# A change to a kernel

A Trainium2 kernel in raw Bass. Each change is traced through the code before it is run; then its result is given, and at the end why.

## The inputs

The reference program's inputs, by name, type and shape:

~~~text
dense_ctx: float32 [2048, 16]
ids: int32 [2048, 39]
tbl_0: float32 [1000, 32]
tbl_1: float32 [125000, 32]
tbl_2: float32 [12500, 32]
tbl_3: float32 [1250, 32]
tbl_4: float32 [1000, 32]
tbl_5: float32 [1250, 32]
tbl_6: float32 [125000, 32]
tbl_7: float32 [125000, 32]
tbl_8: float32 [1250, 32]
tbl_9: float32 [1250, 32]
tbl_10: float32 [1000, 32]
tbl_11: float32 [125000, 32]
tbl_12: float32 [1250, 32]
tbl_13: float32 [1000, 32]
tbl_14: float32 [125000, 32]
tbl_15: float32 [125000, 32]
tbl_16: float32 [1000, 32]
tbl_17: float32 [125000, 32]
tbl_18: float32 [1250, 32]
tbl_19: float32 [12500, 32]
tbl_20: float32 [1250, 32]
tbl_21: float32 [1250, 32]
tbl_22: float32 [1250, 32]
tbl_23: float32 [12500, 32]
tbl_24: float32 [12500, 32]
tbl_25: float32 [1250, 32]
tbl_26: float32 [1000, 32]
tbl_27: float32 [1250, 32]
tbl_28: float32 [1000, 32]
tbl_29: float32 [1000, 32]
tbl_30: float32 [12500, 32]
tbl_31: float32 [1250, 32]
tbl_32: float32 [12500, 32]
tbl_33: float32 [1250, 32]
tbl_34: float32 [1000, 32]
tbl_35: float32 [1000, 32]
tbl_36: float32 [1000, 32]
tbl_37: float32 [1250, 32]
tbl_38: float32 [1250, 32]
W_top1: float32 [208, 512]
b_top1: float32 [512]
W_top2: float32 [512, 256]
b_top2: float32 [256]
W_top3: float32 [256, 1]
L0_rec_W1: float32 [1521, 128]
L0_rec_W2: float32 [2496, 128]
~~~

## The kernel

This version passes the check below. Parts that the changes do not touch are left out, as marked.

~~~python
# ... lines 1 to 3 stand in the diff
F32 = mybir.dt.float32
BF16 = mybir.dt.bfloat16
I16 = mybir.dt.int16
I32 = mybir.dt.int32
ALU = mybir.AluOpType
ACT = mybir.ActivationFunctionType
P = 128
F = 39
D = 32
Q = 4
HID = 64
HALF_HID = HID // 2
FIN1 = 64
CONV2 = 128
B = 2048
TILES = B // P
CHUNKS = 2 * TILES
PAIRS = TILES // 2
PLACES = 32
HALF = PLACES // 2
SAMPLES = HALF * Q
SLICE = HALF * D
COLS = Q * SLICE
THIRDS = 3
ROWS = THIRDS * F
# ... lines 29 to 36 stand in the diff
F1A = -(-F // 4)
F1B = -(-TOP // 4)
F1 = F1A + F1B
GS = HID + F
GM = 2 * F
GROUPS = [3, 3, 2]
SPREAD = 2 * sum(GROUPS[:2])
DENSE = 16
PARTS = [slice(0, 19), slice(19, 32), slice(32, F)]
HOT = [26, 28, 29, 34, 35, 36]
N_HOT = len(HOT)
HOT_ROWS = 1000
HOT_P = 125
HOT_C = HOT_ROWS // HOT_P
HOT_TILES = TILES - 1
HOT_IDS = HOT_TILES * P
# ... lines 53 to 59 stand in the diff
ROTATION = [(0, 0, 0), (1, 2, 5), (4, 10, 12), (15, 19, 18)]
LEFT, = set(range(1, F // 2 + 1)) - {min((ROTATION[v][g] - ROTATION[u][g]) % F, (ROTATION[u][g] - ROTATION[v][g]) % F)
                                     for u, v in PRODUCTS if v < 4 for g in range(THIRDS)}
ROTATION.append((0, LEFT))
COPIES = len(ROTATION)
AGAIN = max(r for rs in ROTATION for r in rs)
XROWS = F + AGAIN
BANKS = 2
# ... lines 68 to 74 stand in the diff
SPILL_AT = [LOAD_ORDER[1], LOAD_ORDER[3], LOAD_ORDER[4]]
def hot_ids_of(n):
# ... lines 77 to 84 stand in the diff
        def sem(name):
            return ctx.enter_context(nc.semaphore(name))
        ids_tile = [sb(f"ids_tile{u}", [P, F], I32) for u in range(2)]
        emb = [sb(f"emb{u}", [P, F * D], F32) for u in range(NEMB)]
        turned = sb("turned", [P, 2, PLACES, GS], F32)
        gst = [turned[:, u] for u in range(2)]
        copies = sb("copies", [P, 2 * COPIES - 1, COLS], F32)
        x_copy = [[copies[0:ROWS, 4 * s + u if u < 4 else 8, :] for s in range(2 if u < 4 else 1)] for u in range(COPIES)]
        blocks = sb("blocks", [P, 2 * RING, SLICE], F32)
        xdiag = sb("xdiag", [P, HALF, GM], F32)
# ... lines 95 to 141 stand in the diff
                    for n, place in enumerate(HOT_PLACE)]
        hot_in = act2[0:N_HOT * TILES, 0, :].bitcast(I32)
        hot_narrow = act2[0:N_HOT * TILES, 1, :].bitcast(I16)[:, 0:P]
        hot_sum = act1[:, :, :].rearrange("p a b -> p (a b)")[:, 0:HOT_TILES * D].rearrange(
            "p (b t d) -> p b t d", b=HOT_BANKS, d=D)
        hidden = ctx.enter_context(nc.psum_tensor("hidden", [P, 2, BANKS, 512], F32))
        sums = ctx.enter_context(nc.psum_tensor("sums", [P, 4, 512], F32))
        gram = sums[:, 0:2, :]
        fin = sums[:, 2, :]
        misc = sums[:, 3, :]
        fin_conv2 = fin[:, 0:P]
        fin_final1 = fin[:, P:2 * P]
        outs2 = fin[:, 2 * P:4 * P].rearrange("p (m b) -> p m b", m=T2 // P)
# ... lines 155 to 161 stand in the diff
        hot_loaded = sem("hot_loaded")
        hot_index_loaded = [sem(f"hot_index_loaded{n}") for n in range(N_HOT)]
        hot_split = sem("hot_split")
        ones_ready = sem("ones_ready")
        hot_summed = sem("hot_summed")
        hot_copied = sem("hot_copied")
        hot_added = sem("hot_added")
# ... lines 169 to 186 stand in the diff
        copied = [[sem(f"copied{u}_{s}") for s in range(len(x_copy[u]))] for u in range(COPIES)]
        multiplied = sem("multiplied")
        hid_pairs = sem("hid_pairs")
# ... lines 190 to 198 left out
        l1_done = sem("l1_done")
        l1_act = sem("l1_act")
        l2_done = sem("l2_done")
# ... lines 202 to 215 stand in the diff
        SPILLS = 2 * len(PARTS) - 1
        N_GROUPS = len(GROUPS)
        PAIRS_A_CHUNK = STEPS * BANKS
        PAIRS_A_TILE = 2 * PAIRS_A_CHUNK
        GATHERS = F - N_HOT
# ... lines 221 to 224 left out
        def gram_places(k, chunk, j):
            n = GROUPS[j] * Q
            col = k % 2 * HALF * Q + 2 * sum(GROUPS[:j]) * Q + k // 2 * P
            group = hidden[:, j] if chunk == CHUNKS - 1 and j < 2 else gram
            return slice(col, col + 2 * n), group[:, :, 0:n * F].rearrange("p u (b i) -> p i u b", i=F)
        def late(chunk, j):
            return chunk == CHUNKS - 1 or chunk == CHUNKS - 2 and j == N_GROUPS - 1
        def gathers(tile, s):
            part = PARTS[s]
            each = len([f for f in range(part.start, part.stop) if f not in HOT])
            first = len([f for f in range(part.start, part.stop) if f not in HOT[:N_FIRST]])
            return each * (tile // 2 + 1) + (first - each if tile % 2 == 0 else 0)
        def loads_done(u, tile, k):
            return 16 * len(ROTATION[u]) * (tile + 1 if len(x_copy[u]) == 2 else 2 * tile + k + 1)
        @block.sync
# ... lines 240 to 282 stand in the diff
                             ).then_inc(ids_loaded[u], 16)
            def spill(p, u, some=range(len(PARTS))):
                tile = 2 * p + u
                if since(tile, 2) and 0 in some:
                    for v in range(COPIES):
                        for k in range(2):
                            if k or len(x_copy[v]) == 2:
# ... lines 290 to 297 stand in the diff
                            sp.wait_ge(placed, tile)
                        else:
                            sp.wait_ge(first_placed, N_FIRST)
                    if s == len(PARTS) - 1:
                        sp.wait_ge(spilled_first[u], 16 * 2 * (p + 1))
                        sp.dma_start(xt[u, F:F + AGAIN, :, :].rearrange("f h n -> (f h n)").rearrange("(a b) -> a b", a=16),
                                     xt[u, 0:AGAIN, :, :].rearrange("f h n -> (f h n)").rearrange("(a b) -> a b", a=16)
                                     ).then_inc(spilled[u], 16)
                    for h in range(2):
                        sp.dma_start(
                            xt[u, part, h, :].rearrange("f (s d) -> s f d", d=D),
                            emb[u][h::2, part.start * D:part.stop * D].rearrange("s (f d) -> s f d", d=D),
                        ).then_inc(spilled[u] if s else spilled_first[u], 16)
                if tile + 2 < TILES and len(PARTS) - 1 in some:
                    next_ids(p, u)
            def load_copies(p, u, k):
                chunk = 4 * p + 2 * u + k
# ... lines 315 to 321 stand in the diff
                        sp.wait_ge(multiplied, pairs_done(chunk - ahead, COPY_USES[v][-1], BANKS - 1))
                    elif v == 4:
                        sp.wait_ge(cleared, 3)
                    else:
                        sp.wait_ge(hot_summed, HOT_DONE[chunk])
# ... lines 327 to 342 stand in the diff
            def look_up(u, first=False, during=None):
                at = 0
                for f in range(F):
                    if f in (HOT[:N_FIRST] if first else HOT):
# ... lines 347 to 352 left out
                    s = [part.start <= f < part.stop for part in PARTS].index(True)
                    pool.indirect_dma_start(
                        out=emb[u][:, f * D:(f + 1) * D], out_offset=None, in_=tables[f],
                        in_offset=bass.IndirectOffsetOnAxis(ap=ids_tile[u][:, f:f + 1], axis=0),
                    ).then_inc(gathered[u][s], 16)
            for u in range(2):
                pool.wait_ge(ids_loaded[u], 16)
                look_up(u, u == 0)
            for p in range(PAIRS - 1):
                for u in range(2):
                    pool.wait_ge(ids_loaded[u], 16 * (p + 2))
# ... lines 364 to 367 left out
        def _(pe):
            halves = (slice(0, 64), slice(64, 128))
            def hidden_step(k, chunk, t):
                if t == 0 and since(chunk, 2):
                    pe.wait_ge(hid_turned, 2 * chunk - 2)
                for bank in range(BANKS):
                    pe.wait_ge(multiplied, pairs_done(chunk, t, bank))
                    for c in range(2):
                        at = 2 * ((PAIRS_A_CHUNK * k + BANKS * t + bank) % RING) + c
                        mm = nc.tensor.matmul(hidden[64 * c:64 * c + 64, k % 2, bank, :],
                                              w_pairs[0:ROWS, t, bank * HALF_HID:bank * HALF_HID + HID],
                                              blocks[0:ROWS, at, :], start=(t == 0), stop=(t == LAST))
                    mm.then_inc(hid_pairs, 1)
# ... lines 381 to 386 stand in the diff
                into = gram
                if chunk == CHUNKS - 1 and j < 2:
                    into = hidden[:, j]
# ... lines 390 to 394 left out
                for r in range(2 * GROUPS[j]):
                    place = 2 * sum(GROUPS[:j]) + r
                    for half in range(2):
                        rows = slice(64 * half, 64 * half + 64)
                        mm = nc.tensor.matmul(into[0:GS, half, r * GM:(r + 1) * GM],
                                              gst[k // 2][rows, 2 * place + k % 2, :],
                                              xdiag[rows, place, :], start=True, stop=True)
                mm.then_inc(gram_filled, 1)
            def final_sums(tile, u, j):
# ... lines 404 to 412 left out
                for n in range(n_all * j // 3, n_all * (j + 1) // 3):
                    if n < FH:
                        for c in halves:
                            mm = nc.tensor.matmul(fin_conv2[c, :], w_fin2[:, n, c], gram2[:, n, cols],
                                                  start=(n == 0), stop=(n == FH - 1))
                    else:
                        h = n - FH
                        c = h % 2
                        mm = nc.tensor.matmul(fin_final1[64 * c:64 * c + 64, :], w_fin1[:, h, :],
                                              gram1[:, h, cols], start=(h < 2), stop=(h >= F1 - 2))
                if j == 2:
                    mm.then_inc(fin_done, 1)
            def layer1(tile):
                pe.wait_ge(fin_out, 3 * (tile + 1))
                if since(tile, 1):
                    pe.wait_ge(y_copied, tile)
                for m in range(T1 // P):
                    for c in halves:
# ... lines 431 to 437 stand in the diff
                pe.wait_ge(l1_act, tile + 1)
                for m in range(T2 // P):
                    for c in range(T1 // P):
                        for h in halves:
                            mm = nc.tensor.matmul(outs2[h, m, :], wt2[:, c, m * P:(m + 1) * P][:, h], act1[:, c, :],
                                                  start=(c == 0), stop=(c == T1 // P - 1))
                mm.then_inc(l2_done, 1)
            def layer3(tile):
                pe.wait_ge(l2_act, tile + 1)
                for c in range(T2 // P):
                    for h in halves:
# ... lines 449 to 467 stand in the diff
                if n == 0:
                    pe.wait_ge(hot_split, 2)
                pe.wait_ge(ones_ready, HOT_C * (n + 1))
                banks = hot_banks(n)
                skip = hot_ids_of(n) - HOT_IDS
                for t in range(HOT_TILES):
                    for c in range(HOT_C):
                        mm = nc.tensor.matmul(banks[:, t // BANK_TILES, t % BANK_TILES],
                                              hot_ones[n][:, c, skip + t * P:skip + (t + 1) * P],
                                              upper[:, :, n, c, :], start=(c == 0), stop=(c == HOT_C - 1))
                for c in range(HOT_C if skip else 0):
                    for s in range(3):
# ... lines 480 to 497 stand in the diff
                    for t in range(STEPS):
                        hidden_step(k, chunk, t)
                        if t in (2, 4, 6):
# ... lines 501 to 509 left out
                        if not first:
                            tile = 2 * p - 2 + k // 2
                            if k % 2 == 0 and t == 4:
                                layer1(tile)
                            if k % 2 == 0 and t == 6:
                                layer2(tile)
# ... lines 516 to 522 stand in the diff
            gram_group(3, CHUNKS - 1, 1)
            layer1(TILES - 2)
            gram_group(3, CHUNKS - 1, 2)
            layer2(TILES - 2)
            layer3(TILES - 2)
            for j in range(3):
# ... lines 529 to 536 stand in the diff
                if since(chunk, 1):
                    act.wait_ge(hid_turned, 2 * chunk - 1)
                for bank in range(BANKS):
                    act.wait_ge(hid_pairs, pairs_done(chunk, LAST, bank))
                    for c in range(2):
                        q, other = 2 * c + bank, 2 * c + 1 - bank
                        op = nc.scalar.activation(hid_high[32 * q:32 * q + 32, :],
                                                  hidden[32 * other:32 * other + 32, k % 2, bank, :], ACT.Copy)
                op.then_inc(hid_sorted, 1)
                act.wait_ge(hid_sorted, 2 * chunk + 1)
                for q in (1, 3):
                    rows = slice(32 * q, 32 * q + 32)
                    op = nc.scalar.activation(hidden[rows, k % 2, 0, :], hidden[rows, k % 2, 1, :], ACT.Copy)
                op.then_inc(hid_sorted, 1)
            def place(tile):
                rows = emb[tile % 2][:, :].rearrange("p (f d) -> p f d", d=D)
                for n in range(N_HOT):
                    if n and HOT[n] == HOT[n - 1] + 1:
# ... lines 555 to 558 left out
            def spread_x(k, tile, chunk, part):
# ... lines 560 to 565 left out
                if since(chunk, 1):
                    act.wait_ge(gram_filled, N_GROUPS * (chunk - 1) + 2 + part)
                for q in range(Q):
                    rows = slice(32 * q, 32 * q + 32)
# ... lines 570 to 573 left out
            def gram_copy(k, tile, chunk, j):
# ... lines 575 to 585 left out
                for c in range(4):
                    rows = slice(c * SLOT, (c + 1) * SLOT)
                    copy(gram1[rows, 0:len(range(c, F, 4))], slice(c, F, 4), slice(HID, HID + SLOT))
                    rows = slice(c * SLOT, c * SLOT + TOP)
                    copy(gram1[rows, F1A:F1A + len(range(c, TOP, 4))], slice(SLOT + c, F, 4),
                         slice(HID + SLOT, GS), last_copy=(c == 3))
            def fin_half_copy(tile):
                act.wait_ge(fin_done, tile + 1)
                nc.scalar.activation(fin_half[:, :], fin_final1[64:128, :], ACT.Copy).then_inc(fin_half_out, 1)
# ... lines 595 to 604 left out
            def pair_body(p, first):
                for k in range(4):
                    chunk, tile, done = 4 * p + k, 2 * p + k // 2, 2 * p - 2 + k // 2
                    for t in range(STEPS):
                        if t == LAST:
                            sort_hidden(k, chunk)
                            if chunk == CHUNKS - 1:
                                fin_half_copy(TILES - 2)
# ... lines 613 to 623 left out
                            spread_x(k, tile, chunk, t // 2 - 2)
            act.dma_start(row_number[:, :], hot_rows).then_inc(hot_loaded, 16)
# ... lines 626 to 642 stand in the diff
                    nc.scalar.activation(emb[0][:, HOT[n] * D:(HOT[n] + 1) * D], first_rows(n), ACT.Copy).then_inc(first_placed, 1)
                if n:
                    act.wait_ge(hot_ready, n)
                nc.scalar.activation(hot_sum, hot_banks(n)[:, :, :, 2, :], ACT.Copy).then_inc(hot_copied, 1)
            act.wait_ge(hot_ready, N_HOT)
# ... lines 648 to 654 stand in the diff
            gram_copy(3, TILES - 1, CHUNKS - 1, 1)
            gram_copy(3, TILES - 1, CHUNKS - 1, 2)
            fin_half_copy(TILES - 1)
            relu1(TILES - 1)
            relu2(TILES - 1)
        @block.vector
        def _(dve):
            def turn_x(p, u):
                tile = 2 * p + u
                for s, part in enumerate(PARTS):
                    dve.wait_ge(gathered[u][s], 16 * gathers(tile, s))
                if tile:
                    dve.wait_ge(placed, tile)
                else:
                    dve.wait_ge(first_placed, N_FIRST)
                if since(tile, 2):
                    dve.wait_ge(gram_filled, 2 * N_GROUPS * (tile - 1))
                nc.vector.transpose(gst[u][:, :, HID:GS].rearrange("p r f -> p f r"),
                                    emb[u][:, :].rearrange("p (f d) -> p f d", d=D)).then_inc(xt_ready, 1)
            def two_slices(tile, bank):
                return tile[:, :].rearrange("p (c b n) -> p c b n", c=2, b=BANKS)[:, :, bank, :]
            def multiply(p, k, t):
                chunk = 4 * p + k
                u, v = PRODUCTS[t]
                for w in (u, v):
                    if COPY_USES[w][0] == t:
                        dve.wait_ge(copied[w][k % len(x_copy[w])], loads_done(w, 2 * p + k // 2, k % 2))
# ... lines 682 to 695 left out
            def copy_gram2(chunk, j):
# ... lines 697 to 699 left out
                nc.vector.tensor_copy(gram2[HID:P, 0:FH - 1, cols].rearrange("p h (u b) -> p h u b", u=2),
                                      g[0:HID, 1:F:2]).then_inc(gram2_out, 1)
# ... lines 702 to 706 left out
            def turn_hidden(k, chunk):
                for high in (1, 0):
# ... lines 709 to 711 left out
                    source = hid_high[:, :] if high else hidden[:, k % 2, 0, :]
                    nc.vector.transpose(gst[k // 2][:, k % 2::2, high * HALF_HID:high * HALF_HID + HALF_HID],
                                        source.rearrange("p (r d) -> p r d", d=D)).then_inc(hid_turned, 1)
            def final_copy(tile):
                dve.wait_ge(fin_half_out, tile + 1)
                nc.vector.tensor_tensor(z_rest[0:FIN1, :], fin_final1[0:FIN1, :], fin_half[:, :],
                                        ALU.add).then_inc(fin_out, 1)
                nc.vector.tensor_scalar(z_conv2[:, :], fin_conv2, 1.0, None, ALU.mult).then_inc(fin_out, 1)
                at = tile % 4 * 32
                nc.vector.tensor_scalar(z_rest[FIN1:FIN1 + DENSE, :], dense_rows[at:at + DENSE, tile // 4, :],
                                        1.0, None, ALU.mult).then_inc(fin_out, 1)
            def y_copy(tile):
# ... lines 724 to 736 stand in the diff
            dve.wait_ge(hot_split, 1)
            nc.vector.tensor_tensor(hot_table[:, 2], hot_table[:, 1], flat[:, 1], ALU.subtract).then_inc(hot_split, 1)
            def indices_to_ones(n):
                dve.wait_ge(hot_index_loaded[n], 16)
                for c in range(HOT_C):
                    nc.vector.tensor_scalar(hot_ones[n][:, c, :], hot_index[n], row_number[0:HOT_P, c:c + 1], None,
                                            ALU.is_equal).then_inc(ones_ready, 1)
            def add_parts(n):
                dve.wait_ge(hot_copied, n + 1)
                banks = hot_banks(n)
                nc.vector.tensor_tensor(hot_sum, banks[:, :, :, 1, :], hot_sum, ALU.add).then_inc(hot_added, 1)
# ... lines 748 to 785 stand in the diff
                for k in range(4):
                    done = 2 * p - 2 + k // 2
                    for t in range(STEPS):
                        if t == 0 and (k or not first):
                            turn_hidden((k - 1) % 4, 4 * p + k - 1)
                        of, step = (k, t + AHEAD) if t + AHEAD < STEPS else (k + 1, t + AHEAD - STEPS)
                        if step == 0 and of % 2 == 0 and not (last_pair and of == 4):
                            turn_x(p + of // 4, of // 2 % 2)
# ... lines 794 to 796 left out
                            final_copy(done)
                        if t == 3 and k % 2 and not first:
# ... lines 799 to 808 stand in the diff
            pair_body(PAIRS - 1, False, True)
            copy_gram2(CHUNKS - 2, N_GROUPS - 1)
            turn_hidden(3, CHUNKS - 1)
            final_copy(TILES - 2)
            copy_gram2(CHUNKS - 1, 0)
            copy_gram2(CHUNKS - 1, 1)
            relu(TILES - 2, l1_done, [outs1[:, m, :] for m in range(T1 // P)], bias1, act1, l1_act)
            copy_gram2(CHUNKS - 1, 2)
            relu(TILES - 2, l2_done, [outs2[:, m, :] for m in range(T2 // P)], bias2, act2, l2_act)
# ... lines 818 to 860 stand in the diff
~~~

## The check

Each version is built for the chip and then run in the instruction-level simulator with its race detector on. The run must end, and the outputs must be finite and agree with the reference within bounds. A version can fail by a data race, a semaphore race, a deadlock, NaN or inf, wrong values, a read of memory that it has not written, or a refusal by the build. The simulator fills memory that was never written with NaN and refuses most reads of bytes that still belong to an earlier tile.

## Change 1, to the kernel above

~~~diff
--- before.py
+++ after.py
@@ -1,3 +1,4 @@
+import itertools
 from contextlib import ExitStack
 import concourse.bass as bass
 from concourse import mybir
@@ -29,8 +30,6 @@
 PRODUCTS = [(0, 4), (0, 1), (0, 2), (1, 2), (0, 3), (1, 3), (2, 3)]
 STEPS = len(PRODUCTS)
 LAST = STEPS - 1
-W1T = -(-F * F // P)
-W1LAST = F * F - (W1T - 1) * P
 FH = -(-F // 2)
 SLOT = 32
 TOP = F - SLOT
@@ -53,7 +52,7 @@
 N_FIRST = 3
 BANK_TILES = 5
 HOT_BANKS = HOT_TILES // BANK_TILES
-HOT_PLACE = [0, 1, 0, 1, 2, 1][:N_HOT]
+HOT_PLACE = [0, 2, 1, 2, 1, 2][:N_HOT]
 HOT_DONE = [N_HOT - HOT_PLACE[::-1].index(u) for u in range(2)]
 T1 = 512
 T2 = 256
@@ -68,7 +67,6 @@
 PAIR = [(0, 2), (1, 3)]
 RING = 4
 AHEAD = 3
-SOONER = 4
 NEMB = 2
 COPY_USES = [[t for t, uv in enumerate(PRODUCTS) if u in uv] for u in range(COPIES)]
 LOAD_ORDER = sorted(range(COPIES), key=lambda u: COPY_USES[u][0])
@@ -77,8 +75,9 @@
     return B if n < N_FIRST else HOT_IDS
 def since(count, first):
     return count >= first
-def build(nc, dense, ids, hot_ids, hot_rows, tables, W_top1, b_top1, W_top2, b_top2, W_top3, W1, W2,
-          fold_c, to_columns_c, to_samples_c, xt, hot_t, y_out):
+N_FIN = FH * CONV2 + F1 * FIN1 + F1B * FIN1
+N_MLP = 2 * T1 + T1 // P * T2 + T1 // P + 2 * (T2 // P)
+def build(nc, dense, ids, hot_ids, hot_rows, tables, pairs, finals, layers, xt, hot_t, y_out):
     with ExitStack() as ctx:
         def sb(name, shape, dt):
             return ctx.enter_context(nc.sbuf_tensor(name, shape, dt))
@@ -95,47 +94,31 @@
         arena = sb("arena", [P, (FH + F1) * 2 * P], F32)
         gram2 = arena[:, 0:FH * 2 * P].rearrange("p (h b) -> p h b", h=FH)
         gram1 = arena[:, FH * 2 * P:].rearrange("p (h b) -> p h b", h=F1)
-        w_fin2 = sb("w_fin2", [P, FH, CONV2], F32)
-        w_fin1 = sb("w_fin1", [P, F1, FIN1], F32)
-        w_swapped = sb("w_swapped", [P, F1B, FIN1], F32)
+        weights = sb("weights", [P, N_FIN + N_MLP], F32)
+        ends = list(itertools.accumulate([0, FH * CONV2, F1 * FIN1, F1B * FIN1, T1, T1, T1 // P * T2, T1 // P, T2 // P, T2 // P]))
+        w_fin2, w_fin1, w_swapped, wt1a, wt1b, wt2, bias1, bias2, wt3 = [weights[:, a:b] for a, b in zip(ends, ends[1:])]
+        w_fin2 = w_fin2.rearrange("p (h n) -> p h n", h=FH)
+        w_fin1 = w_fin1.rearrange("p (h n) -> p h n", h=F1)
+        w_swapped = w_swapped.rearrange("p (h n) -> p h n", h=F1B)
+        wt2 = wt2.rearrange("p (m n) -> p m n", m=T1 // P)
         w_pairs = sb("w_pairs", [P, STEPS, HID + HALF_HID], F32)
         hid_high = sb("hid_high", [P, 512], F32)
-        to_columns = sb("to_columns", [P, P], F32)
-        to_samples = sb("to_samples", [P, P], F32)
         fin_half = sb("fin_half", [FIN1, P], F32)
         z_conv2 = sb("z_conv2", [P, P], F32)
         z_rest = sb("z_rest", [FIN1 + DENSE, P], F32)
         dense_rows = sb("dense_rows", [P, TILES // 4, P], F32)
-        wt1a = sb("wt1a", [CONV2, T1], F32)
-        wt1b = sb("wt1b", [FIN1 + DENSE, T1], F32)
-        wt2 = sb("wt2", [P, T1 // P, T2], F32)
         act1 = sb("act1", [P, T1 // P, P], F32)
         act2 = sb("act2", [P, T2 // P, P], F32)
-        dense_in = hid_high[:, 0:TILES * DENSE].rearrange("p (t c) -> p t c", t=TILES)
-        wt3 = sb("wt3", [P, T2 // P], F32)
-        bias1 = sb("bias1", [P, T1 // P], F32)
-        bias2 = sb("bias2", [P, T2 // P], F32)
         y_col = sb("y_col", [P, TILES], F32)
-        y_row = sb("y_row", [TILES, P], F32)
         looked_up = sb("looked_up", [P, HOT_TILES, N_HOT, D], F32)
         row_number = sb("row_number", [P, HOT_C], F32)
-        n_fold = W1T * STEPS * P // 2
-        n_w1p = W1T * 3 * HID // 2
-        fold = arena[:, 0:n_fold].bitcast(BF16).rearrange("p (t c) -> p t c", t=W1T)
-        w1_parts = arena[:, n_fold:n_fold + n_w1p].bitcast(BF16).rearrange("p (s t k) -> p s t k", s=3, t=W1T)
-        o = n_fold + n_w1p
-        w1_in = arena[:, o:o + W1T * HID].rearrange("p (t k) -> p t k", t=W1T)
-        w1_rem = arena[:, o + W1T * HID:o + 2 * W1T * HID].rearrange("p (t k) -> p t k", t=W1T)
-        o_end = o + 2 * W1T * HID
+        w_mirrored = xdiag[:, :, :].rearrange("p a b -> p (a b)")[0:ROWS, 0:STEPS * (HID + HALF_HID)].rearrange("p (t k) -> p t k", t=STEPS)
         part = N_HOT * HOT_C * D
-        words = turned[:, :, :, :].rearrange("p u r f -> p (u r f)")
-        hot_table = words[0:HOT_P, 0:3 * part].rearrange("p (s n) -> p s n", s=3)
-        upper = words[0:HOT_P, 0:3 * part].bitcast(BF16).rearrange("p (s n c d h) -> p s n c d h", s=3, n=N_HOT, c=HOT_C, h=2)
+        hot_table = weights[0:HOT_P, 0:3 * part].rearrange("p (s n) -> p s n", s=3)
+        upper = weights[0:HOT_P, 0:3 * part].bitcast(BF16).rearrange("p (s n c d h) -> p s n c d h", s=3, n=N_HOT, c=HOT_C, h=2)
         upper = upper[:, :, :, :, :, 1]
         some = blocks[:, :, :].rearrange("p a b -> p (a b)").bitcast(I16)
-        rest = words[:, 3 * part:].bitcast(I16)
-        hot_index = [(some[0:HOT_P, n * B:n * B + hot_ids_of(n)] if n < 4 else
-                      rest[0:HOT_P, (n - 4) * HOT_IDS:(n - 3) * HOT_IDS]) for n in range(N_HOT)]
+        hot_index = [some[0:HOT_P, n % 4 * B:n % 4 * B + hot_ids_of(n)] for n in range(N_HOT)]
         ones_places = [copies[0:HOT_P, 0:4, :].rearrange("p a b -> p (a b)"),
                        copies[0:HOT_P, 4:8, :].rearrange("p a b -> p (a b)"), arena[0:HOT_P, :]]
         hot_ones = [ones_places[place].bitcast(BF16)[:, 0:HOT_C * hot_ids_of(n)].rearrange("p (c n) -> p c n", c=HOT_C)
@@ -155,7 +138,6 @@
         outs1 = misc[:, :].rearrange("p (m b) -> p m b", m=T1 // P)
         ids_loaded = [sem(f"ids_loaded{u}") for u in range(2)]
         gathered = [[sem(f"gathered{u}_{s}") for s in range(len(PARTS))] for u in range(NEMB)]
-        consts_loaded = sem("consts_loaded")
         hot_in_loaded = sem("hot_in_loaded")
         hot_cast = sem("hot_cast")
         hot_stored = sem("hot_stored")
@@ -169,18 +151,13 @@
         hot_ready = sem("hot_ready")
         placed = sem("placed")
         first_placed = sem("first_placed")
-        fold_loaded = sem("fold_loaded")
         w1_loaded = sem("w1_loaded")
         fin_loaded = sem("fin_loaded")
         fin_weights = sem("fin_weights")
         mlp_loaded = sem("mlp_loaded")
-        zeroed = sem("zeroed")
-        w1_split = sem("w1_split")
-        w_folded = sem("w_folded")
         w_ready = sem("w_ready")
+        dense_loaded = sem("dense_loaded")
         cleared = sem("cleared")
-        dense_turned = sem("dense_turned")
-        dense_ready = sem("dense_ready")
         xt_ready = sem("xt_ready")
         spilled_first = [sem(f"spilled_first{u}") for u in range(2)]
         spilled = [sem(f"spilled{u}") for u in range(2)]
@@ -202,14 +179,12 @@
         l2_act = sem("l2_act")
         y_done = sem("y_done")
         y_copied = sem("y_copied")
-        y_turned = sem("y_turned")
-        y_ready = sem("y_ready")
         stored = sem("stored")
         def hot_banks(n):
-            place = hidden[:, :, :, :].rearrange("p u b c -> p (u b) c") if n % 2 else sums
+            place = hidden[:, :, :, :].rearrange("p u b c -> p (u b) c") if n % 2 == 0 else sums
             return place[:, 0:HOT_BANKS, 0:BANK_TILES * 3 * D].rearrange("p b (t s d) -> p b t s d", s=3, d=D)
         def first_rows(n):
-            place = hidden[:, 1, 0, :] if n % 2 else sums[:, HOT_BANKS - 1, :]
+            place = hidden[:, 1, 0, :] if n % 2 == 0 else sums[:, HOT_BANKS - 1, :]
             return place[:, BANK_TILES * 3 * D:BANK_TILES * 3 * D + D]
         ids_t = ids.rearrange("(t p) f -> t p f", p=P)
         block = ctx.enter_context(nc.Block())
@@ -240,43 +215,17 @@
         def _(sp):
             sp.dma_start(ids_tile[0][:, :], ids_t[0]).then_inc(ids_loaded[0], 16)
             sp.dma_start(hot_in, hot_ids.rearrange("n (t p) -> (n t) p", p=P)).then_inc(hot_in_loaded, 16)
-            sp.wait_ge(zeroed, 1)
+            sp.dma_start(w_pairs[0:ROWS, :, :], pairs[0]).then_inc(w1_loaded, 16)
+            sp.dma_start(w_mirrored, pairs[1]).then_inc(w1_loaded, 16)
             sp.wait_ge(hot_cast, 1)
             sp.dma_start(hot_t.rearrange("n (t p) -> (n t) p", p=P), hot_narrow).then_inc(hot_stored, 16)
             sp.wait_ge(hot_stored, 16)
             for n in range(N_HOT):
+                if n >= 4:
+                    sp.wait_ge(ones_ready, HOT_C * (n - 3))
                 sp.dma_start(hot_index[n], hot_t[n, B - hot_ids_of(n):].partition_broadcast(HOT_P)).then_inc(hot_index_loaded[n], 16)
-                if n == 0:
-                    w1_hid = W1[0:(W1T - 1) * P, 0:HID].rearrange("(t p) k -> p t k", p=P)
-                    sp.dma_start(w1_in[:, 0:W1T - 1, :], w1_hid).then_inc(w1_loaded, 16)
-                    sp.dma_start(w1_in[0:W1LAST, W1T - 1, :], W1[(W1T - 1) * P:F * F, 0:HID]).then_inc(w1_loaded, 16)
-            sp.dma_start(ids_tile[1][:, :], ids_t[1]).then_inc(ids_loaded[1], 16)
-            def load_w2():
-                sp.wait_ge(zeroed, 4)
-                sp.dma_start(w_fin2[:, 0:FH - 1, :],
-                             W2[0:(FH - 1) * P, :].rearrange("(h p) n -> p h n", p=P)).then_inc(fin_loaded, 16)
-                sp.dma_start(w_fin2[0:HID, FH - 1, :], W2[(FH - 1) * P:F * HID, :]).then_inc(fin_loaded, 16)
-            def load_weights():
-                w1_fin = W1[:, HID:HID + FIN1].rearrange("(i j) k -> j i k", j=F)
-                for c in range(4):
-                    rows = slice(c * SLOT, (c + 1) * SLOT)
-                    top = slice(c * SLOT, c * SLOT + TOP)
-                    n = len(range(c, F, 4))
-                    n_top = len(range(c, TOP, 4))
-                    sp.dma_start(w_fin1[rows, 0:n, :], w1_fin[0:SLOT, c::4, :]).then_inc(fin_loaded, 16)
-                    sp.dma_start(w_fin1[top, F1A:F1A + n_top, :],
-                                 w1_fin[SLOT:F, SLOT + c::4, :]).then_inc(fin_loaded, 16)
-                    sp.dma_start(w_swapped[rows, 0:n_top, :],
-                                 w1_fin[SLOT + c::4, 0:SLOT, :].rearrange("i j k -> j i k")).then_inc(fin_loaded, 16)
-                with nc.allow_non_contiguous_dma(reason="a few hundred words"):
-                    sp.dma_start(wt3[:, :], W_top3.rearrange("(m p) n -> p (m n)", p=P)).then_inc(mlp_loaded, 16)
-                    sp.dma_start(bias1[:, :], b_top1.rearrange("(m p) -> p m", p=P)).then_inc(mlp_loaded, 16)
-                    sp.dma_start(bias2[:, :], b_top2.rearrange("(m p) -> p m", p=P)).then_inc(mlp_loaded, 16)
-                sp.dma_start(wt1a[:, :], W_top1[FIN1:FIN1 + CONV2, :]).then_inc(mlp_loaded, 16)
-                sp.dma_start(wt1b[0:FIN1, :], W_top1[0:FIN1, :]).then_inc(mlp_loaded, 16)
-                sp.dma_start(wt1b[FIN1:FIN1 + DENSE, :],
-                             W_top1[FIN1 + CONV2:FIN1 + CONV2 + DENSE, :]).then_inc(mlp_loaded, 16)
-                sp.dma_start(wt2[:, :, :], W_top2.rearrange("(m p) n -> p m n", p=P)).then_inc(mlp_loaded, 16)
+                if n == 3:
+                    sp.dma_start(ids_tile[1][:, :], ids_t[1]).then_inc(ids_loaded[1], 16)
             def next_ids(p, u):
                 sp.wait_ge(gathered[u][len(PARTS) - 1], 16 * gathers(2 * p + u, len(PARTS) - 1))
                 sp.dma_start(ids_tile[u][:, :], ids_t[bass.ds(2 * p + 2 + u, 1)].rearrange("o p f -> (o p) f")
@@ -290,8 +239,6 @@
                                 sp.wait_ge(copied[v][k % len(x_copy[v])], loads_done(v, tile - 2, k))
                 for s in some:
                     part = PARTS[s]
-                    if s == 1 and tile == 0:
-                        load_w2()
                     sp.wait_ge(gathered[u][s], 16 * gathers(tile, s))
                     if s == 1:
                         if tile:
@@ -315,7 +262,7 @@
                 if k == 0:
                     sp.wait_ge(spilled[u], 16 * SPILLS * (p + 1))
                 for v in LOAD_ORDER:
-                    if v in SPILL_AT and k == 1 and SOONER <= chunk // 2 + 1 < TILES:
+                    if v in SPILL_AT and k == 1 and chunk // 2 + 1 < TILES and (chunk > 1 or v != SPILL_AT[-1]):
                         spill((chunk // 2 + 1) // 2, 1 - u, [SPILL_AT.index(v)])
                     ahead = len(x_copy[v])
                     if since(chunk, ahead):
@@ -327,16 +274,21 @@
                     for g, r in enumerate(ROTATION[v]):
                         sp.dma_start(x_copy[v][k % ahead][g::THIRDS, :],
                                      xt[u, r:r + F, k, :]).then_inc(copied[v][k % ahead], 16)
+                if chunk == 1:
+                    spill(0, 1, [len(PARTS) - 1])
             for tile in range(TILES):
                 p, u = tile // 2, tile % 2
-                if tile < SOONER:
+                if tile == 0:
                     spill(p, u)
                 load_copies(p, u, 0)
                 if tile == 1:
-                    load_weights()
+                    sp.wait_ge(hot_summed, N_HOT)
+                    sp.dma_start(weights[:, 0:N_FIN], finals).then_inc(fin_loaded, 16)
                 load_copies(p, u, 1)
-            sp.wait_ge(y_ready, 1)
-            sp.dma_start(y_out.rearrange("(t p) c -> t (p c)", p=P), y_row[:, :]).then_inc(stored, 16)
+                if tile == 1:
+                    sp.dma_start(weights[:, N_FIN:], layers).then_inc(mlp_loaded, 16)
+            sp.wait_ge(y_copied, TILES)
+            sp.dma_start(y_out, y_col[:, :]).then_inc(stored, 16)
             sp.wait_ge(stored, 16)
         @block.gpsimd
         def _(pool):
@@ -381,6 +333,8 @@
             def gram_group(k, chunk, j):
                 if j == 0:
                     pe.wait_ge(hid_turned, 2 * chunk + 2)
+                    if chunk == 0:
+                        pe.wait_ge(hot_ready, N_HOT)
                 if j in (0, 2):
                     pe.wait_ge(xdiag_ready, 2 * chunk + 1 + j // 2)
                 group = N_GROUPS * chunk + j
@@ -431,7 +385,7 @@
                         nc.tensor.matmul(outs1[c, m, :], wt1a[:, m * P:(m + 1) * P][:, c], z_conv2[:, :],
                                          start=True, stop=False)
                     for c in halves:
-                        mm = nc.tensor.matmul(outs1[c, m, :], wt1b[:, m * P:(m + 1) * P][:, c], z_rest[:, :],
+                        mm = nc.tensor.matmul(outs1[c, m, :], wt1b[0:FIN1 + DENSE, m * P:(m + 1) * P][:, c], z_rest[:, :],
                                               start=False, stop=True)
                 mm.then_inc(l1_done, 1)
             def layer2(tile):
@@ -449,19 +403,7 @@
                         mm = nc.tensor.matmul(misc[h, 0:1], act2[:, c, h], wt3[:, c:c + 1],
                                               start=(c == 0), stop=(c == T2 // P - 1))
                 mm.then_inc(y_done, 1)
-            def fold_weights():
-                pe.wait_ge(w1_split, 5)
-                pe.wait_ge(fold_loaded, 16)
-                for m in range(STEPS):
-                    for s in range(3):
-                        for r in range(W1T):
-                            mm = nc.tensor.matmul(misc[:, m * HID:(m + 1) * HID], fold[:, r, m * P:(m + 1) * P],
-                                                  w1_parts[:, s, r, :], start=(s == 0 and r == 0),
-                                                  stop=(s == 2 and r == W1T - 1))
-                mm.then_inc(w_folded, 1)
             def look_up(n):
-                if n == 1:
-                    pe.wait_ge(dense_ready, 1)
                 if n >= 2:
                     pe.wait_ge(hot_ready, n - 1)
                     pe.wait_ge(first_placed, min(n - 1, N_FIRST))
@@ -480,18 +422,11 @@
                         mm = nc.tensor.matmul(first_rows(n), hot_ones[n][:, c, 0:P], upper[:, s, n, c, :],
                                               start=(c == 0 and s == 0), stop=(c == HOT_C - 1 and s == 2))
                 mm.then_inc(hot_summed, 1)
-            pe.wait_ge(consts_loaded, 48)
-            for t in range(TILES):
-                mm = nc.tensor.matmul(hidden[0:DENSE, t // 8, t // 4 % 2, (t % 4) * P:(t % 4 + 1) * P],
-                                      dense_in[:, t, :], to_columns[:, :], start=True, stop=True)
-            mm.then_inc(dense_turned, 1)
             for n in range(N_HOT):
-                if n == 3:
-                    fold_weights()
                 look_up(n)
-            pe.wait_ge(hot_ready, N_HOT)
+            pe.wait_ge(hot_ready, N_HOT - 1)
             pe.wait_ge(first_placed, N_FIRST)
-            pe.wait_ge(w_ready, 2)
+            pe.wait_ge(w_ready, 1)
             def pair_body(p, first):
                 for k in range(4):
                     chunk = 4 * p + k
@@ -516,7 +451,7 @@
                             if k % 2 and t == 2:
                                 layer3(tile)
             pair_body(0, True)
-            pe.wait_ge(mlp_loaded, 16 * 7)
+            pe.wait_ge(mlp_loaded, 16)
             for p in range(1, PAIRS):
                 pair_body(p, False)
             gram_group(3, CHUNKS - 1, 0)
@@ -529,8 +464,6 @@
                 final_sums(TILES - 1, 1, j)
             for layer in (layer1, layer2, layer3):
                 layer(TILES - 1)
-            pe.wait_ge(y_copied, TILES)
-            nc.tensor.matmul(fin[0:TILES, 0:P], y_col[:, :], to_samples[:, :], start=True, stop=True).then_inc(y_turned, 1)
         @block.scalar
         def _(act):
             def sort_hidden(k, chunk):
@@ -626,17 +559,7 @@
             for n, f in enumerate(HOT):
                 act.dma_start(hot_table[:, 0, n * HOT_C * D:(n + 1) * HOT_C * D],
                               tables[f].rearrange("(p c) d -> p (c d)", c=HOT_C)).then_inc(hot_loaded, 16)
-            act.dma_start(to_columns[:, :], to_columns_c).then_inc(consts_loaded, 16)
-            act.dma_start(to_samples[:, :], to_samples_c).then_inc(consts_loaded, 16)
-            act.dma_start(dense_in, dense.rearrange("(t p) c -> p t c", p=P)).then_inc(consts_loaded, 16)
-            act.wait_ge(hot_index_loaded[1], 16)
-            act.dma_start(fold, fold_c).then_inc(fold_loaded, 16)
-            act.wait_ge(dense_turned, 1)
-            for c in range(4):
-                op = nc.scalar.activation(
-                    dense_rows[32 * c:32 * c + DENSE, :, :].rearrange("p (a b) n -> p a b n", a=2),
-                    hidden[0:DENSE, :, :, c * P:(c + 1) * P], ACT.Copy)
-            op.then_inc(dense_ready, 1)
+            act.dma_start(dense_rows[:, :, :], dense).then_inc(dense_loaded, 16)
             for n in range(N_HOT):
                 act.wait_ge(hot_summed, n + 1)
                 if n < N_FIRST:
@@ -648,7 +571,7 @@
             place(1)
             act.wait_ge(cleared, 3)
             pair_body(0, True)
-            act.wait_ge(mlp_loaded, 16 * 7)
+            act.wait_ge(mlp_loaded, 16)
             for p in range(1, PAIRS):
                 pair_body(p, False)
             gram_copy(3, TILES - 1, CHUNKS - 1, 0)
@@ -724,13 +647,14 @@
                 dve.wait_ge(y_done, tile + 1)
                 nc.vector.tensor_scalar(y_col[:, bass.ds(tile, 1)], misc[:, 0:1], 1.0, None,
                                         ALU.mult).then_inc(y_copied, 1)
-            nc.vector.memset(w1_in[96:P, W1T - 1, :], 0.0).then_inc(zeroed, 1)
-            nc.vector.memset(w_fin2[:, FH - 1, :], 0.0).then_inc(zeroed, 1)
-            nc.vector.memset(w_fin1[:, :, :], 0.0).then_inc(zeroed, 1)
-            nc.vector.memset(w_swapped[:, :, :], 0.0).then_inc(zeroed, 1)
+            nc.vector.memset(arena[:, (FH - 1) * 2 * P:], 0.0).then_inc(cleared, 1)
             dve.wait_ge(hot_in_loaded, 16)
             nc.vector.tensor_copy(hot_narrow, hot_in).then_inc(hot_cast, 1)
-            nc.vector.memset(arena[:, o_end:], 0.0).then_inc(cleared, 1)
+            nc.vector.memset(x_copy[4][0], 0.0).then_inc(cleared, 1)
+            dve.wait_ge(w1_loaded, 32)
+            nc.vector.tensor_tensor(w_pairs[0:ROWS, :, :], w_pairs[0:ROWS, :, :], w_mirrored, ALU.add).then_inc(w_ready, 1)
+            dve.wait_ge(w_ready, 1)
+            nc.vector.memset(xdiag[:, :, :], 0.0).then_inc(cleared, 1)
             dve.wait_ge(hot_loaded, 16 * (N_HOT + 1))
             flat = upper.rearrange("p s n c d -> p s (n c d)")
             nc.vector.tensor_tensor(hot_table[:, 1], hot_table[:, 0], flat[:, 0], ALU.subtract).then_inc(hot_split, 1)
@@ -748,38 +672,15 @@
                 dve.wait_ge(hot_added, n + 1)
                 nc.vector.tensor_tensor(looked_up[:, :, n, :].rearrange("p (b t) d -> p b t d", b=HOT_BANKS),
                                         banks[:, :, :, 0, :], hot_sum, ALU.add).then_inc(hot_ready, 1)
-            indices_to_ones(0)
-            dve.wait_ge(w1_loaded, 32)
-            nc.vector.tensor_copy(w1_parts[:, 0], w1_in).then_inc(w1_split, 1)
-            dve.wait_ge(w1_split, 1)
-            nc.vector.tensor_tensor(w1_rem, w1_in, w1_parts[:, 0], ALU.subtract).then_inc(w1_split, 1)
-            dve.wait_ge(w1_split, 2)
-            nc.vector.tensor_copy(w1_parts[:, 1], w1_rem).then_inc(w1_split, 1)
-            dve.wait_ge(w1_split, 3)
-            nc.vector.tensor_tensor(w1_in, w1_rem, w1_parts[:, 1], ALU.subtract).then_inc(w1_split, 1)
-            dve.wait_ge(w1_split, 4)
-            nc.vector.tensor_copy(w1_parts[:, 2], w1_in).then_inc(w1_split, 1)
-            indices_to_ones(1)
-            nc.vector.memset(xdiag[:, :, :], 0.0).then_inc(cleared, 1)
-            nc.vector.memset(x_copy[4][0], 0.0).then_inc(cleared, 1)
-            dve.wait_ge(hot_summed, 1)
-            indices_to_ones(2)
-            add_parts(0)
-            dve.wait_ge(hot_summed, 2)
-            indices_to_ones(3)
-            add_parts(1)
-            dve.wait_ge(w_folded, 1)
-            folded = misc[:, 0:STEPS * HID].rearrange("p (m k) -> p m k", k=HID)
-            nc.vector.tensor_copy(w_pairs[:, :, 0:HID], folded).then_inc(w_ready, 1)
-            nc.vector.tensor_copy(w_pairs[:, :, HID:], folded[:, :, 0:HALF_HID]).then_inc(w_ready, 1)
-            indices_to_ones(4)
-            add_parts(2)
-            dve.wait_ge(hot_summed, 4)
-            indices_to_ones(5)
+            dve.wait_ge(cleared, 3)
+            for n in range(3):
+                indices_to_ones(n)
             for n in range(3, N_HOT):
-                add_parts(n)
+                add_parts(n - 3)
+                dve.wait_ge(hot_summed, n - 1)
+                indices_to_ones(n)
             def add_swapped():
-                dve.wait_ge(fin_loaded, 16 * 14)
+                dve.wait_ge(fin_loaded, 16)
                 nc.vector.tensor_tensor(w_fin1[:, F1A - F1B:F1A, :], w_fin1[:, F1A - F1B:F1A, :], w_swapped[:, :, :],
                                         ALU.add).then_inc(fin_weights, 1)
             def pair_body(p, first, last_pair):
@@ -799,10 +700,15 @@
                             y_copy(done)
                         if t == 0 and k == 3 and first:
                             add_swapped()
+            turn_x(0, 0)
             dve.wait_ge(ones_ready, HOT_C * N_HOT)
-            turn_x(0, 0)
+            for n in range(N_HOT - 3, N_HOT - 1):
+                add_parts(n)
             for t in range(AHEAD):
                 multiply(0, 0, t)
+                if t == 1:
+                    add_parts(N_HOT - 1)
+            dve.wait_ge(dense_loaded, 16)
             pair_body(0, True, False)
             for p in range(1, PAIRS - 1):
                 pair_body(p, False, False)
@@ -818,43 +724,59 @@
             y_copy(TILES - 2)
             final_copy(TILES - 1)
             y_copy(TILES - 1)
-            dve.wait_ge(y_turned, 1)
-            nc.vector.tensor_copy(y_row[:, :], fin[0:TILES, 0:P]).then_inc(y_ready, 1)
-def constants():
+def layouts(W1, W2, W_top1, b_top1, W_top2, b_top2, W_top3, dense):
     import numpy as np
-    fold = np.zeros((W1T * P, STEPS * P), "bfloat16")
-    def pair(i, j, column):
-        fold[i * F + j, column] = fold[j * F + i, column] = 1
+    order = [32 * (2 * h + q) + 2 * (2 * sum(GROUPS[:j]) + r) + k for k in range(2) for j in range(len(GROUPS))
+             for h in range(2) for r in range(2 * GROUPS[j]) for q in range(2)]
+    numbers = np.full((P, HOT_C), -1, "float32")
+    numbers[0:HOT_P] = np.arange(HOT_ROWS).reshape(HOT_P, HOT_C)
+    w1 = W1.reshape(F, F, HID + FIN1)
+    pairs = np.zeros((2, ROWS, STEPS, HID + HALF_HID), "float32")
     for t, (u, v) in enumerate(PRODUCTS):
         for g in range(min(len(ROTATION[u]), len(ROTATION[v]))):
             for i in range(F):
-                pair((i + ROTATION[u][g]) % F, (i + ROTATION[v][g]) % F, t * P + THIRDS * i + g)
-    fold = np.ascontiguousarray(fold.reshape(W1T, P, STEPS * P).transpose(1, 0, 2))
-    order = [32 * (2 * h + q) + 2 * (2 * sum(GROUPS[:j]) + r) + k for k in range(2) for j in range(len(GROUPS))
-             for h in range(2) for r in range(2 * GROUPS[j]) for q in range(2)]
-    to_columns = np.eye(P, dtype="float32")[:, order]
-    numbers = np.full((P, HOT_C), -1, "float32")
-    numbers[0:HOT_P] = np.arange(HOT_ROWS).reshape(HOT_P, HOT_C)
-    return fold, to_columns, np.ascontiguousarray(to_columns.T), numbers
+                a, b = (i + ROTATION[u][g]) % F, (i + ROTATION[v][g]) % F
+                for side, row in enumerate([w1[a, b], w1[b, a]][0:1 if a == b else 2]):
+                    pairs[side, THIRDS * i + g, t, 0:HID] = row[0:HID]
+                    pairs[side, THIRDS * i + g, t, HID:] = row[0:HALF_HID]
+    fin2 = np.zeros((FH, P, CONV2), "float32")
+    fin2.reshape(FH * P, CONV2)[0:F * HID] = W2
+    fin1 = np.zeros((P, F1, FIN1), "float32")
+    swapped = np.zeros((P, F1B, FIN1), "float32")
+    w1_fin = w1[:, :, HID:]
+    for c in range(4):
+        n, n_top = len(range(c, F, 4)), len(range(c, TOP, 4))
+        fin1[c * SLOT:(c + 1) * SLOT, 0:n] = w1_fin[c::4, 0:SLOT].transpose(1, 0, 2)
+        fin1[c * SLOT:c * SLOT + TOP, F1A:F1A + n_top] = w1_fin[SLOT + c::4, SLOT:F].transpose(1, 0, 2)
+        swapped[c * SLOT:(c + 1) * SLOT, 0:n_top] = w1_fin[0:SLOT, SLOT + c::4]
+    finals = np.concatenate([fin2.transpose(1, 0, 2).reshape(P, -1), fin1.reshape(P, -1), swapped.reshape(P, -1)], 1)
+    top1 = np.zeros((2, P, T1), "float32")
+    top1[0] = W_top1[FIN1:FIN1 + CONV2]
+    top1[1, 0:FIN1] = W_top1[0:FIN1]
+    top1[1, FIN1:FIN1 + DENSE] = W_top1[FIN1 + CONV2:]
+    layers = np.concatenate([top1[0], top1[1], W_top2.reshape(T1 // P, P, T2).transpose(1, 0, 2).reshape(P, -1),
+                             b_top1.reshape(-1, P).T, b_top2.reshape(-1, P).T, W_top3.reshape(-1, P).T], 1)
+    rows = np.zeros((4, SLOT, TILES // 4, P), "float32")
+    rows[:, 0:DENSE] = dense.reshape(TILES // 4, 4, P, DENSE)[:, :, order].transpose(1, 3, 0, 2)
+    return order, {"hot_rows": numbers, "pairs": pairs, "finals": np.ascontiguousarray(finals),
+                   "layers": np.ascontiguousarray(layers), "dense_rows": rows.reshape(P, TILES // 4, P)}
 def kernel(**inputs):
     import numpy as np
     import concourse.bacc as bacc
     from concourse.bass_utils import run_bass_kernel_spmd
     nc = bacc.Bacc("TRN2", target_bir_lowering=False, num_devices=1)
-    fold, to_columns, to_samples, numbers = constants()
-    arrays = {n: np.ascontiguousarray(inputs[n]) for n in
-              ["dense_ctx", "ids", *[f"tbl_{f}" for f in range(F)], "W_top1", "b_top1", "W_top2", "b_top2",
-               "W_top3", "L0_rec_W1", "L0_rec_W2"]}
-    arrays |= {"fold": fold, "to_columns": to_columns, "to_samples": to_samples, "hot_rows": numbers,
-               "hot_ids": np.ascontiguousarray(inputs["ids"][:, HOT].T)}
+    order, arrays = layouts(*[np.asarray(inputs[n]) for n in ["L0_rec_W1", "L0_rec_W2", "W_top1", "b_top1", "W_top2", "b_top2", "W_top3", "dense_ctx"]])
+    arrays |= {n: np.ascontiguousarray(inputs[n]) for n in ["ids", *[f"tbl_{f}" for f in range(F)]]}
+    arrays["hot_ids"] = np.ascontiguousarray(inputs["ids"][:, HOT].T)
     arrays = {f"in_{n}": a for n, a in arrays.items()}
     d = {n: nc.dram_tensor(n, a.shape, mybir.dt.from_np(a.dtype), kind="ExternalInput").ap()
          for n, a in arrays.items()}
-    y = nc.dram_tensor("out_y", (B, 1), F32, kind="ExternalOutput").ap()
+    y = nc.dram_tensor("out_y", (P, TILES), F32, kind="ExternalOutput").ap()
     xt = nc.dram_tensor("xt", (2, XROWS, 2, SAMPLES * D), F32, kind="Internal").ap()
     hot_t = nc.dram_tensor("hot_t", (N_HOT, B), I16, kind="Internal").ap()
-    build(nc, d["in_dense_ctx"], d["in_ids"], d["in_hot_ids"], d["in_hot_rows"], [d[f"in_tbl_{f}"] for f in range(F)], d["in_W_top1"], d["in_b_top1"],
-          d["in_W_top2"], d["in_b_top2"], d["in_W_top3"], d["in_L0_rec_W1"], d["in_L0_rec_W2"],
-          d["in_fold"], d["in_to_columns"], d["in_to_samples"], xt, hot_t, y)
+    build(nc, d["in_dense_rows"], d["in_ids"], d["in_hot_ids"], d["in_hot_rows"], [d[f"in_tbl_{f}"] for f in range(F)],
+          d["in_pairs"], d["in_finals"], d["in_layers"], xt, hot_t, y)
     r = run_bass_kernel_spmd(nc, [arrays], core_ids=[0])
-    return r.results[0]["out_y"]
+    out = np.empty((TILES, P), "float32")
+    out[:, order] = np.asarray(r.results[0]["out_y"]).T
+    return out.reshape(B, 1)
~~~

### Trace

1. Inventory, in diff order.
 - Constants: W1T, W1LAST, SOONER go; HOT_PLACE becomes [0,2,1,2,1,2]; N_FIN, N_MLP added.
 - SBUF: one `weights` tile replaces nine; `w_mirrored` lies in xdiag; hot_table moves from `turned` to `weights`; hot_index 4 and 5 reuse slots 0 and 1 of `blocks`.
 - Semaphores: fold, dense and y-turn ones removed; dense_loaded added.
 - PSUM: hot_banks and first_rows swap parity.
 - SP: pairs loads, ones_ready waits, earlier spills, two weight loads, direct y store.
 - PE: fold, dense turn and y turn removed; hot_ready waits changed.
 - ACT: dense load replaces the turn.
 - DVE: new clears, w_pairs add, reordered hot work.
 - Host: layouts, output order.

2. Sizes. F1A=10, F1B=2, F1=12, FH=20. N_FIN = 2560+768+128 = 3456; N_MLP = 512+512+1024+4+2+2 = 2056; the tile has 5512 words. `ends` has ten values for nine names, and the order of `finals` and `layers` matches. part=6*8*32=1536, so hot_table covers words 0..4607, across both loads. Does a load overwrite `upper` while PE reads it? `sp.wait_ge(hot_summed, N_HOT)` stands before the finals load, and the layers load is issued later by SP. PE waited `hot_split, 2`, so DVE's uses are ordered too. Closed.

3. w_pairs: both loads go to w1_loaded and DVE waits 32, their full total. w_mirrored is 7*96=672 of xdiag's 1248 words. The add increments w_ready; DVE waits it before the xdiag memset. PE waits w_ready 1 and reads rows 0:ROWS only, all loaded. ACT spreads into xdiag after `cleared, 3`. Closed.

4. hot_index: blocks holds 8*512 words = 8192 int16, four slots of 2048. n=4 waits ones_ready 8, the end of the reads of slot 0; n=5 waits 16, the end of slot 1. DVE's ones for n=0 and 1 need only earlier loads, so no cycle. `multiply`, which writes blocks, follows `dve.wait_ge(ones_ready, 48)`. Closed.

5. hot_ones: place 0 holds n=0; place 1 n=2,4; place 2 (arena) n=1,3,5. In the loop n=3 waits hot_summed 2, n=4 waits 3, n=5 waits 4: each covers the previous user (1, 2, 3). HOT_DONE = [1, 5], so chunk 0 loads copies 0..3 after n=0 and chunk 1 loads copies 4..7 after n=4. The 2048-id ones need 8*2048*2 bytes = 8192 words, arena's full width. Closed.

6. Does arena lose its cleared words? n=1 covers all columns on partitions 0..124, so unused gram rows hold bf16 pairs of 0 or 1, finite as fp32. Partitions 125..127 keep the memset, which starts at word 19*256, before gram1 and over the last gram2 block. The host pads the weights there with zeros, so products are zero. `dve.wait_ge(cleared, 3)` orders memset and ones.

7. PSUM parity: n=0,2,4 use hidden, n=1,3,5 use sums. PE starts pair_body after hot_ready 5 and first_placed 3: hidden was last read by add_parts(4), which makes the fifth hot_ready, and by first_rows(2). Sums may still be read by ACT and DVE for n=5. Can PE write sums meanwhile? The first sums write is gram_group chunk 0, j=0, which waits `hot_ready, N_HOT`; later groups and final_sums follow in PE order. The Trainium skill says a collision is per bank and quadrant; hidden and sums are different banks. Closed.

8. DVE order for deadlock. look_up(3) needs hot_ready 2, from add_parts(1) in trip n=4; look_up(4) needs 3, from add_parts(2) in trip n=5; neither waits on a later ones. turn_x(0,0) needs gathers and first_placed 3, which ACT reaches after hot_summed 3 and hot_ready 2. Then add_parts(3) and (4) allow look_up(5) and hidden steps. multiply t=0,1 fills the ring of four; it needs copies 0, 4, 1 of chunk 0, behind hot_summed 1 and cleared 3. add_parts(5) follows, needing hot_copied 6, which needs hot_ready 5 and hot_summed 6. multiply t=2 then needs PE, which has its hot_ready 5. No cycle.

9. turn_x now runs early: `turned` no longer holds hot_table, so its write meets no reader. Closed.

10. Spills. LOAD_ORDER is [0,4,1,2,3], SPILL_AT [4,2,3]. In chunk 1 parts 0 and 1 of tile 1 go before copies 4 and 2, part 2 after the loop. Part 1 waits placed 1, which needs hot_ready 6; by step 8 that depends only on chunk 0. Then `spilled[1]` reaches five DMAs' 80 before chunk 2. Tiles 2 and 3 now spill at chunks 3 and 5, and wait for the copies of tiles 0 and 1 before overwriting xt. Could placed 2 come too late? ACT's place calls in pair_body lie in left-out lines; the tiles from 4 on used this same placement, but whether the first pair differs cannot be read. DVE's turn_x(1,0), at k=3, t=4, also needs placed 2 before chunk 3 ends.

11. Weights in time: add_swapped at k=3, t=0 waits fin_loaded 16; SP issues finals before loading chunk 3, after chunk 2, so DVE's multiplies ahead are not circular. mlp_loaded 16 is one DMA; PE and ACT wait it after the first pair, before layer1. dense_loaded is waited before final_copy. The PE wait before final_sums is in left-out lines; fin_weights still follows the load.

12. Host layout. Pairs: side 0 plus side 1 gives w1[a,b]+w1[b,a], once where a==b, at row 3i+g as fold had; copy 4's missing third is zero in both weights and memset rows. fin1[j, n] = w1[c+4n, j], the top block and swapped[i, n] = w1[i, 32+c+4n] equal the removed DMAs. Dense rows come as (tile%4, column, tile//4, order), matching `at` and `tile // 4`. y_col[p, t] is sample order[p]; `out[:, order] = y.T` undoes it. SP waits y_copied 16 before the store. Closed.

13. Weighing: no fault is found. The riskiest access is finals over hot_table, closed by `sp.wait_ge(hot_summed, N_HOT)`; next the sums banks, closed by the new wait in gram_group. What is left is spill timing against unseen place calls. The forecast is a pass.

Verdict before the run: it passes the check (chance of passing: 80 in 100).

### Result

The version passed the check. It also gave the right result on a Trainium2 chip.

## Why change 1 passed

A near version failed with a data race:

~~~text
RaceCondition: Single-core race (core 0)
WRITE(xdiag) without proper synchronization with prior op READ(xdiag) which is DVE instruction #4, but this WRITE is only synchronized with DVE instructions through #0.
Prior Instruction I-9708 : DVE TensorTensor wait:S[w1_loaded]>=32 out=[dt.float32@w_pairs_set:[[672, 117], [1, 672]]] in=[dt.float32@w_pairs_set:[[672, 117], [1, 672]], dt.float32@xdiag_set:[[1248, 117], [1, 672]]] op=AluOpType.add  update:S[w_ready]++1
Current Instruction I-9709 : DVE Memset out=[dt.float32@xdiag_set:[[1248, 128], [1, 1248]]] mode=Const constant=0  update:S[cleared]++1
~~~

From that version to this one:

~~~diff
--- before.py
+++ after.py
@@ -654,4 +654,5 @@
             dve.wait_ge(w1_loaded, 32)
             nc.vector.tensor_tensor(w_pairs[0:ROWS, :, :], w_pairs[0:ROWS, :, :], w_mirrored, ALU.add).then_inc(w_ready, 1)
+            dve.wait_ge(w_ready, 1)
             nc.vector.memset(xdiag[:, :, :], 0.0).then_inc(cleared, 1)
             dve.wait_ge(hot_loaded, 16 * (N_HOT + 1))
@@ -672,4 +673,5 @@
                 nc.vector.tensor_tensor(looked_up[:, :, n, :].rearrange("p (b t) d -> p b t d", b=HOT_BANKS),
                                         banks[:, :, :, 0, :], hot_sum, ALU.add).then_inc(hot_ready, 1)
+            dve.wait_ge(cleared, 3)
             for n in range(3):
                 indices_to_ones(n)
~~~

The easiest place to break is the xdiag memory. `w_mirrored` is a view of it (7*96 = 672 of 1248 words on 117 rows). DVE adds that view into `w_pairs` and then clears all of xdiag with a memset, so the clear overwrites bytes the add reads. Both instructions are on DVE. `dve.wait_ge(w_ready, 1)` between them keeps the version right: the add increments `w_ready` on completion.

The near version lacked that line. Its message names the pair outright: the TensorTensor I-9708 reads xdiag, and the Memset I-9709 is "only synchronized with DVE instructions through #0". The deciding rule is the message's: a DVE write over bytes that an earlier DVE instruction reads needs a wait or an explicit drain. The Trainium skill's Vector page agrees that engine order alone is no fence, but it measures read after write. What this write-after-read pair would do on a chip was not run.

The near version also lacked `dve.wait_ge(cleared, 3)` before the first `indices_to_ones`. That likely orders the arena memset before the ones that n=1 writes into arena; a version without only that line was not run.

The other moved memory is ordered as well: finals over `upper` by `sp.wait_ge(hot_summed, N_HOT)`, and the sums banks by the new `hot_ready` wait in `gram_group`.

The trace in hindsight. The forecast was right. Step 3 decided it with "DVE waits it before the xdiag memset", and step 6 closed the arena pair; step 13 nevertheless ranked finals over hot_table as the riskiest.

Step 8 is false in "which ACT reaches after hot_summed 3 and hot_ready 2": the third `first_placed` increment comes at n=2, ahead of that trip's `hot_ready` wait, so only `hot_ready` 1, waited at n=1, precedes it. The deadlock argument stands.

Step 10 left open whether `placed` 2 comes in time, since the `place` calls stand in left-out lines; the completed run settles that. Step 11 rested on an unseen wait before `final_sums`.

To carry over. When a setup operand is laid over a buffer that the same VectorE queue then clears, look for a wait that shows the reader complete, or an explicit drain, between the read and the clear.
